# A change to a kernel

A Trainium2 kernel in raw Bass. Each change is traced through the code before it is run; then its result is given, and at the end why.

## The inputs

From the reference program:

~~~python
kernel_name = 'mk_flamingo_gated_d2_seqx_r8_3b70f5'
~~~

The reference program's inputs, by name, type and shape:

~~~text
x: float32 [32, 128, 128]
ctx_1024: float32 [32, 128, 128]
g_xattn: float32 [2]
g_ffn: float32 [2]
L0_xattn_ifgate_w: float32 [16, 384]
L0_xattn_ifgate_b: float32 [16]
L0_xattn_outnorm_w: float32 [128]
L0_ffn_W1: float32 [512, 128]
L0_ffn_b1: float32 [512]
L0_ffn_W2: float32 [128, 512]
L0_ffn_b2: float32 [128]
L1_ffn_gate_weight: float32 [8, 128]
L1_ffn_w1: float32 [8, 512, 128]
L1_ffn_b1: float32 [8, 512]
L1_ffn_w2: float32 [8, 128, 512]
L1_ffn_b2: float32 [8, 128]
~~~

## The kernel

This version passes the check below. Parts that the changes do not touch are left out, as marked.

~~~python
import math
from contextlib import ExitStack
import concourse.bass as bass
import concourse.mybir as mybir
F32 = mybir.dt.float32
BF16 = mybir.dt.bfloat16
I16 = mybir.dt.int16
I32 = mybir.dt.int32
U32 = mybir.dt.uint32
ALU = mybir.AluOpType
ACT = mybir.ActivationFunctionType
AX = mybir.AxisListType.X
P = 128
B = 32
D = 128
NH, DH = 8, 16
HID = 512
NC = HID // P
E = 8
G4 = B // 4
# ... lines 21 to 24 left out
LN_EPS, NORM_EPS, BACKEND_EPS = 1e-5, 1e-6, 5e-5
# ... lines 26 to 39 left out
RADIX = 3.8
LN_R = math.log(RADIX)
UP_W, DIAG_W, MEET_W = 1.079, 0.5395, 1.5
SLACK = 0.41
# ... lines 44 to 51 stand in the diff
        def sb(name, shape, dt=F32):
            return stack.enter_context(nc.sbuf_tensor(name, shape, dt))
        def sem(name):
            return stack.enter_context(nc.semaphore(name))
        xs = sb("xs", [P, B, D])
        cs = sb("cs", [P, B, D])
        xn_w1 = sb("xn_w1", [P, B * D])
        kT_w2 = sb("kT_w2", [P, B * D])
        A = sb("A", [P, 16384])
        Bm = sb("Bm", [P, 14848])
        slab = sb("slab", [P, 2048])
        slab2 = sb("slab2", [P, 512])
        PS = stack.enter_context(nc.psum_tensor("PS", [P, 8, 512], F32))
        xn = xn_w1[:].rearrange("p (b d) -> p b d", b=B)
        kT = kT_w2
        qTm = A[:, 0:8192].rearrange("p (r c) -> p r c", r=2)
        bmask = A[:, 8192:9216].bitcast(BF16).rearrange("p (k h t) -> p k h t", k=4, h=4)
        av = A[:, 10240:12288].rearrange("p (w g t) -> p w g t", w=2, g=G4)
        av_res = A[:, 12288:14336].rearrange("p (w g t) -> p w g t", w=2, g=G4)
        av_cut = A[:, 14336:15360].bitcast(BF16).rearrange("p (w g t) -> p w g t", w=2, g=G4)
# ... lines 72 to 85 left out
        xqi = Bm[:, 8192:10240].bitcast(I16)
        xT2 = A[:, 4800:5824].rearrange("p (s t) -> p s t", s=2)
        less = Bm[:, 12416:12544]
        idw = A[:, 6848:6848 + 2 * LAG + HALF]
        flip = idw[HALF:P, LAG:LAG + HALF]
        dsq = Bm[:, 0:4096].rearrange("p (b j) -> p b j", b=B)
        dd = A[:, QC:QC + NSTEP * QC].rearrange("p (s j) -> p s j", j=QC)
        mins = A[:, 0:NSTEP * QC].rearrange("p (s j) -> p s j", j=QC)
        two_rows = lambda a: A[:, a:a + 2 * QC].bitcast(BF16).rearrange("p (k s j) -> p k s j", k=2, s=2)
        u_t, l_t, m_t = two_rows(6944), two_rows(7072), two_rows(7200)
        zt = A[HALF:P, 7328:7456]
        rr = A[0:B, 7456:7456 + P + 1]
        m64, tot, u64, w64 = (A[0:B, 7600 + P * k:7600 + P * k + P] for k in range(4))
        crossing = A[0:B, 8112:8116]
        rowm = A[0:2 * B, 7600:7600 + P]
        et = A[HALF:P, 7328:7456]
        rt = Bm[:, 4096:4096 + (NSTEP + 1) * RTW].rearrange("p (s w) -> p s w", w=RTW)
        kb = A[:, 8192:8192 + NSTEP * QC].bitcast(BF16).rearrange("p (s j) -> p s j", j=P)
        path = Bm[:, 0:4096].rearrange("p (b j) -> p b j", b=B)
# ... lines 105 to 111 stand in the diff
        w1h = xn_w1[:, 0:2048].bitcast(BF16).rearrange("p (e c t) -> p e c t", e=E, c=NC)
        w1l = xn_w1[:, 2048:4096].bitcast(BF16).rearrange("p (e c t) -> p e c t", e=E, c=NC)
        w2h = kT_w2[:, 0:2048].bitcast(BF16).rearrange("p (e c t) -> p e c t", e=E, c=NC)
        w2l = kT_w2[:, 2048:4096].bitcast(BF16).rearrange("p (e c t) -> p e c t", e=E, c=NC)
        identf = sb("identf", [P, P])
# ... lines 117 to 123 left out
        ones = sb("ones", [P, P])
        selb = slab2[:, 0:256].bitcast(BF16).rearrange("p (k t) -> p k t", k=4)
        pidx = sb("pidx", [P, 8], I32)
        hidx = sb("hidx", [P, 8], I32)
# ... lines 128 to 132 left out
        bns = sb("bns", [P, B, 6])
        lnt = sb("lnt", [P, 8, B])
# ... lines 135 to 138 left out
        tg = sb("tg", [P, 4])
# ... lines 140 to 144 left out
        small_t = sb("small_t", [P, 92])
# ... lines 146 to 165 left out
        pathm = Bm[:, 4096:8192].rearrange("p (b j) -> p b j", b=B)
        hmm = sb("hmm", [P, 2, B])
        selw = A[:, 16000:16384].bitcast(BF16).rearrange("p (k n) -> p k n", k=3)
        eT = sb("eT", [P, 2, B])
        ec = sb("ec", [P, B])
        square = Bm[:, 6656:7680].bitcast(BF16).rearrange("p (b d) -> p b d", b=B // 2)
        cstat = Bm[:, 7680:7776].rearrange("p (b w) -> p b w", w=6)
        cmean = Bm[:, 7776:7808].rearrange("p (b w) -> p b w", w=2)
        wraw = slab[:, 0:2048].rearrange("p (s c) -> p s c", s=4)
        lg = A[:, 15360:15616].rearrange("p (b e) -> p b e", b=B)
        gts = A[:, 15616:15872].rearrange("p (b e) -> p b e", b=B)
        gparts = A[:, 0:384].bitcast(BF16).rearrange("p (g w) -> p g w", g=G4)
        gpT = A[0:96, 384:896].bitcast(BF16)
        b2parts = A[0:96, 896:1152].bitcast(BF16)
# ... lines 180 to 186 stand in the diff
            "pool_step", "dve_step", "act_step",
            "consts_made", "mask_swapped", "small_in", "b2_in", "small_turned", "small_kept", "tg_in_ready", "tg_ready",
            "csq_done", "bn_done", "ln_sqrt", "ln_done", "shift_ready", "ln_half", "q_turned", "c_turned", "q_kept", "k_kept",
            "gates_summed", "gates_kept", "gates_turned", "gates_biased", "gates_capped", "nlf_ready", "cumsum_done", "a_ready", "a_turned",
# ... lines 191 to 194 left out
            "xq_turned", "xqT_kept", "aw_in", "w_scaled", "wq_ready", "wq_turned", "wq_kept",
            "ffn1_done", "gelu_done", "h_scaled", "hq_ready", "b2_added", "ffn2_done", "ffn2_added",
            "less_made", "k_less", "k_moved", "x3_normed", "dsq_act", "x3T_turned", "x3T_kept", "dsum_done", "dsq_ready", "turn_ready", "d_turned", "dist_kept", "rt_ready", "row_done", "min_done", "edge_kept",
# ... lines 198 to 205 stand in the diff
        raw_in = [sem(f"raw_in{c}") for c in range(4)]
        def bank(n, a=0, b=512):
            return PS[:, n, a:b]
        def bankb(n):
            return PS[:, n, 0:256].bitcast(BF16)
        bias_bank_b = PS[:, 6, :].bitcast(BF16)
        def g4(ap, g):
            return ap[:, 4 * g:4 * g + 4]
        def four(ap):
            return ap.rearrange("p (k t) -> p k t", k=4)
        def rep(ap, n):
            return ap.unsqueeze(1).to_broadcast([ap.shape[0], n, ap.shape[1]])
# ... lines 218 to 223 left out
        def spread_out(f):
            return f.rearrange("p (n j) -> p n j", j=4).unsqueeze(3).to_broadcast([P, 8, 4, DH])
        def last(ap, n):
            return ap.unsqueeze(2).to_broadcast([ap.shape[0], ap.shape[1], n])
        def raw_load(sp, n):
            if n >= 4:
                sp.wait_ge(S["raw_turned"], n - 3)
            if n < E:
                dst, src = four(wraw[:, n % 4, :]), m_w1[n].rearrange("(c p) d -> p c d", c=NC)
# ... lines 233 to 239 left out
        def _(sp):
# ... lines 241 to 245 left out
            for c in range(4):
                sp.dma_start(xs[:, 8 * c:8 * c + 8], x[8 * c:8 * c + 8].rearrange("b t d -> t b d")).then_inc(x_in[c], 16)
                sp.dma_start(cs[:, 8 * c:8 * c + 8], ctx_[8 * c:8 * c + 8].rearrange("b t d -> t b d")).then_inc(ctx_in[c], 16)
# ... lines 249 to 263 left out
            for k, blk in enumerate([*range(NS, 3 * NS), *range(NS)]):
                sp.wait_ge(S["bias_added"], k + 1)
                sp.dma_start(out[4 * blk:4 * blk + 4].rearrange("b t d -> t b d"), g4(xs, blk)).then_inc(S["stored"], 16)
            for blk in range(3 * NS, G4):
                sp.wait_ge(S["y_added"], blk * E + (E + 2))
                sp.dma_start(out[4 * blk:4 * blk + 4].rearrange("b t d -> t b d"), g4(xs, blk)).then_inc(S["stored"], 16)
            sp.wait_ge(S["stored"], 16 * G4)
        @block.gpsimd
        def _(pool):
            steps = [0]
            def link(ins):
                steps[0] += 1
                ins.then_inc(S["pool_step"], 1)
                pool.wait_ge(S["pool_step"], steps[0])
# ... lines 278 to 290 left out
            pool.affine_select(out=neg[:], in_=neg[:], compare_op=ALU.is_ge, fill=-BIG, base=0, pattern=line, channel_multiplier=-1).then_inc(S["consts_made"], 1)
# ... lines 292 to 299 left out
            for c in range(4):
                pool.wait_ge(ctx_in[c], 16)
                pool.tensor_copy(vaug[:, 8 * c:8 * c + 8, :, 0:DH].rearrange("p b h w -> p (b h) w"),
                                 cs[:, 8 * c:8 * c + 8, :].rearrange("p b (h w) -> p (b h) w", h=NH)).then_inc(S["vaug_ready"], 1)
# ... lines 304 to 317 left out
            def onto(m):
                pool.tensor_tensor(g4(xs, m), g4(xs, m), four(osq[:, m % 2]), ALU.add).then_inc(S["x2_ready"], 1)
# ... lines 320 to 331 left out
            link(pool.tensor_copy(less, identf[:]))
# ... lines 333 to 335 left out
            pool.wait_ge(S["ln_done"], G4 + 4)
            pool.wait_ge(S["ln_half"], 1)
            pool.wait_ge(S["xq_ready"], 4)
            pool.tensor_tensor(xs[:], xs[:], rep(ab2_b[:], B), ALU.add).then_inc(S["b2_added"], 1)
# ... lines 340 to 343 left out
            link(pool.affine_select(out=own, in_=own, compare_op=ALU.not_equal, fill=1.0, base=0, pattern=line, channel_multiplier=-1))
            pool.affine_select(out=own, in_=own, compare_op=ALU.not_equal, fill=1.0, base=1 - P, pattern=line, channel_multiplier=1).then_inc(S["turn_ready"], 1)
            pool.wait_ge(S["ffn2_done"], G4)
            pool.memset(rt[:, 0, 1:RTW], BIG)
# ... lines 348 to 361 stand in the diff
            b2f = b2blk[:].rearrange("p k d -> p (k d)")
            pool.wait_ge(S["b2_in"], 16 * 12)
            link(pool.tensor_copy(b2parts, b2f))
            pool.tensor_tensor(b2parts[64:96], b2f[64:96], b2parts[64:96], ALU.subtract).then_inc(S["b2_split"], 1)
        @block.scalar
        def _(act):
            steps = [0]
            def link(ins):
                steps[0] += 1
                ins.then_inc(S["act_step"], 1)
                act.wait_ge(S["act_step"], steps[0])
            def ln(n, halves=(0, 1)):
                for h in halves:
                    act.wait_ge(S["bn_done"], 2 * n + h + 1)
                    if n == 1 and h == 0:
                        w = slice(16 * h, 16 * h + 16)
                        link(act.activation(lnt[:, 5, w], lnt[:, 4, w], ACT.Ln, bias=cst[:, 0:1]))
                        act.activation(lnt[:, 7, w], lnt[:, 5, w], ACT.Exp, scale=-0.5).then_inc(S["ln_sqrt"], 1)
                        continue
                    act.activation(lnt[:, 5, 16 * h:16 * h + 16], lnt[:, 4, 16 * h:16 * h + 16], ACT.Sqrt, bias=cst[:, 0:1]).then_inc(S["ln_sqrt"], 1)
            act.sem_inc(S["h_gelu"], 4)
            act.wait_ge(S["tg_in_ready"], 1)
            act.activation(tg[:], tgr[:], ACT.Tanh).then_inc(S["tg_ready"], 1)
            def keep_ctx(g):
                act.wait_ge(S["c_turned"], g + 1)
                act.activation(kT[:, 512 * g:512 * g + 512], bank(2 + g % 2), ACT.Copy).then_inc(S["k_kept"], 1)
# ... lines 388 to 392 left out
            def keep_sums(n):
                act.wait_ge(S["gates_summed"], n + 1)
                act.activation(sums[:, n], bank(4 + n), ACT.Copy).then_inc(S["gates_kept"], 1)
# ... lines 396 to 411 left out
            act.activation(pre, pre, ACT.Tanh, scale=1.0 / GATE_CAP).then_inc(S["gates_capped"], 1)
            act.wait_ge(S["gates_capped"], 1)
            link(act.activation(nlf, pre[:, :, NH:2 * NH], ACT.Exp, scale=-GATE_CAP))
            act.activation(nlf, nlf, ACT.Ln, bias=cst[:, 3:4]).then_inc(S["nlf_ready"], 1)
# ... lines 416 to 420 left out
            for r in range(2):
                for w in range(2):
# ... lines 423 to 426 left out
                    act.activation(fl(av_cut, w), fl(av_res if r else av, w), ACT.Copy).then_inc(S["cut_done"], 1)
            act.wait_ge(S["left_over"], 3)
            act.activation(fl(av_part, 0), fl(av_res, 0), ACT.Identity, scale=pm[:, 4:5]).then_inc(S["part_ready"], 1)
# ... lines 430 to 434 left out
            act.activation(wtmp[:, HID:2 * HID], w2n, ACT.Identity, scale=qs[:, 3:4], bias=cst[:, 2:3]).then_inc(S["w_scaled"], 1)
# ... lines 436 to 440 left out
            def keep_turned(b):
# ... lines 442 to 444 left out
                act.activation(ot[:, b % 2].rearrange("p m t -> p (m t)"), bank(6, 0, 2 * P), ACT.Copy).then_inc(S["ot_kept"], 1)
            def keep(b):
# ... lines 447 to 450 left out
                act.activation(oall[:, b % 16, :].rearrange("p (j w) -> p j w", j=NH), own, ACT.Copy).then_inc(S["o_kept"], 1)
# ... lines 452 to 456 left out
            def roots(m):
# ... lines 458 to 464 left out
                act.activation(f(0), f(2), ACT.Exp, scale=-0.5).then_inc(S["roots_ready"], 1)
            for b in range(B):
                weights_exp(b, 0)
                weights_exp(b, 1)
                if b == 5:
                    act.wait_ge(S["power_ready"], 1)
                    act.activation(pwf[:], iota2[:], ACT.Exp, scale=0.5 * LN_R, bias=cst[:, 4:5]).then_inc(S["powers_made"], 1)
                    act.activation(pwh[:], iota2[:, 0:QC], ACT.Exp, scale=0.5 * LN_R, bias=pm[:, 10:11]).then_inc(S["powers_made"], 1)
# ... lines 473 to 494 left out
            for n in range(2):
                act.wait_ge(S["wq_turned"], n + 1)
                dst = w1q if n == 0 else w2q.rearrange("p c d -> p (c d)")
                act.activation(dst, bankb(5 + n), ACT.Copy).then_inc(S["wq_kept"], 1)
            act.activation(gwarm, cst[:, 0:1], ACT.Gelu)
            def scale_x(c):
                if c >= 2:
                    act.wait_ge(S["ln_done"], G4 + 2 * c - 2)
                w = slice(*XCUTS[c])
                act.activation(xqi[:, w], xn_w1[:, w], ACT.Copy, scale=qs[:, 8:9]).then_inc(S["x_scaled"], 1)
# ... lines 505 to 507 left out
            for nb in range(G4):
                act.wait_ge(S["xq_turned"], nb + 1)
                act.activation(xqT[:, 512 * nb:512 * nb + 512], bankb(nb % 2), ACT.Copy).then_inc(S["xqT_kept"], 1)
                for c in range(NC):
                    act.wait_ge(S["ffn1_done"], NC * nb + c + 1)
                    act.activation(hid[:, c, 512 * nb:512 * nb + 512], bank(2 + c), ACT.Gelu, scale=qs[:, 12:13],
                                   bias=small_t[:, 80 + c:81 + c]).then_inc(S["gelu_done"], 1)
# ... lines 515 to 517 left out
                act.activation(kT[:, 512 * nb:512 * nb + 512], bank(6), ACT.Identity, bias=identf[:, 0:1]).then_inc(S["k_moved"], 1)
            act.preload_act_table_set("sqrt_and_others")
            act.wait_ge(S["scale_ready"], 3)
            for nb in range(G4):
                w = slice(512 * nb, 512 * nb + 512)
                act.activation(hqi[:, :, w], hid[:, :, w], ACT.Copy, scale=qs[:, 16:17]).then_inc(S["h_scaled"], 1)
            ln(2, (0,))
            def norm_column(g):
                act.wait_ge(S["ln_done"], 2 * G4 - 4 + g + 1)
                act.activation(xn[:, 4 * g:4 * g + 4, 0], lnt[:, 6, 4 * g:4 * g + 4], ACT.Copy).then_inc(S["x3_normed"], 1)
            def keep_x3(g):
# ... lines 529 to 531 left out
                act.activation(xT2[:, g % 2, :], bank(g % 2), ACT.Copy, scale=-2.0).then_inc(S["x3T_kept"], 1)
# ... lines 533 to 553 left out
            def pass_edges(e):
                s0, s1 = EACH * e, min(EACH * e + EACH, NSTEP - LAG)
                act.wait_ge(S["row_done"], s1)
                act.activation(rt[HALF:P, s0 + LAG + 1:s1 + LAG + 1, 0], rt[0:HALF, s0 + 1:s1 + 1, QC], ACT.Copy).then_inc(S["edge_kept"], 1)
            def move_codes(m):
                s0 = LAG + MOVE * m
                act.wait_ge(S["code_step"], 2 * (s0 + MOVE))
                act.activation(kb[0:HALF, MOVE * m:MOVE * m + MOVE, QC:P], kb[HALF:P, s0:s0 + MOVE, 0:QC], ACT.Copy).then_inc(S["w_moved"], 1)
# ... lines 562 to 567 left out
            act.activation(zt[:, 0:HALF], PS[0:HALF, 0, 0:HALF], ACT.Copy).then_inc(S["meet_kept"], 1)
            move_codes(MOVES - 2)
            act.wait_ge(S["meet_turned"], 2)
            act.activation(zt[:, HALF:P], PS[0:HALF, 1, 0:HALF], ACT.Copy).then_inc(S["meet_kept"], 1)
            move_codes(MOVES - 1)
            act.wait_ge(S["crossed"], 1)
            act.activation(ee[B:2 * B, HALF:HALF + 1], crossing[:, 3:4], ACT.Copy, scale=MEET_W).then_inc(S["enter_ready"], 1)
            def high(n):
                act.wait_ge(S["raw_turned"], n + 1)
                act.activation(weights(n)[0][:, n % E], four(bank(4 + n % 4)), ACT.Copy).then_inc(S["raw_kept"], 1)
            def rest(n):
                act.wait_ge(S["w_left"], n + 1)
                act.activation(weights(n)[1][:, n % E], four(bank(4 + n % 4)), ACT.Copy).then_inc(S["w_split"], 1)
            for n in range(2 * E + 1):
                if n < 2 * E:
                    high(n)
# ... lines 584 to 603 stand in the diff
                    act.wait_ge(S["h_ready"], blk * (E * NC) + (e * NC + c + 1))
                    b1 = small_t[:, 48 + e * NC + c:49 + e * NC + c]
                    act.activation(hf[:, e % 2, c, :], bank(c), ACT.Gelu_apprx_tanh, bias=b1).then_inc(S["h_gelu"], 1)
# ... lines 607 to 614 stand in the diff
                gelu(blk + 1, 0)
                keep_y(blk, E - 1)
            for e in range(1, E):
                gelu(NS, e)
                if e == 1:
                    act.wait_ge(S["gt_turned"], 1)
                    act.activation(gpT, bias_bank_b[0:96], ACT.Copy).then_inc(S["gt_kept"], 1)
                elif e <= 5:
                    for g in (2 * e - 4, 2 * e - 3):
                        act.wait_ge(S["gb_done"], g + 1)
                        act.activation(gbias[:, 512 * g:512 * g + 512], bank(6 + g % 2), ACT.Copy).then_inc(S["gb_kept"], 1)
            with act.Fori(NS + 1, G4) as blk:
                for e in range(E):
                    gelu(blk, e)
        @block.vector
        def _(dve):
            steps = [0]
            def link(ins):
                steps[0] += 1
                ins.then_inc(S["dve_step"], 1)
                dve.wait_ge(S["dve_step"], steps[0])
            def ts(out, a, s1, s2, op0, op1=ALU.bypass):
                return dve.tensor_scalar(out, a, s1, s2, op0, op1)
            def ln_stats(n, h):
                w = slice(16 * h, 16 * h + 16)
                t = lambda k: lnt[:, k, w]
                dve.tensor_tensor(t(0), bns[:, w, 1], bns[:, w, 4], ALU.add)
                dve.tensor_tensor(t(1), bns[:, w, 1], bns[:, w, 4], ALU.subtract)
                link(dve.tensor_tensor(t(2), bns[:, w, 2], bns[:, w, 5], ALU.add))
                ts(t(3), t(0), 0.5, None, ALU.mult)
                link(dve.tensor_tensor(t(6), t(1), t(1), ALU.mult))
                link(ts(t(6), t(6), 0.25, None, ALU.mult))
                dve.scalar_tensor_tensor(out=t(4), in0=t(2), scalar=1.0 / D, in1=t(6), op0=ALU.mult, op1=ALU.add).then_inc(S["bn_done"], 1)
            def ln_scales(n, h):
                w = slice(16 * h, 16 * h + 16)
                dve.wait_ge(S["ln_sqrt"], 2 * n + h + 1)
                if n == 1 and h == 0:
                    t, y = lnt[:, 1, w], lnt[:, 7, w]
                    link(dve.tensor_tensor(t, y, y, ALU.mult))
                    link(dve.scalar_tensor_tensor(out=t, in0=lnt[:, 4, w], scalar=LN_EPS, in1=t, op0=ALU.add, op1=ALU.mult))
                    link(ts(t, t, -0.5, 1.5, ALU.mult, ALU.add))
                    link(dve.tensor_tensor(y, y, t, ALU.mult))
                else:
                    link(dve.reciprocal(lnt[:, 7, w], lnt[:, 5, w]))
            def ln_apply(h, src, dst, groups=range(4)):
                for b in range(16 * h + 4 * groups[0], 16 * h + 4 * groups[-1] + 4):
                    ins = ts(dst[:, b, :], src[:, b, :], lnt[:, 3, b:b + 1], lnt[:, 7, b:b + 1], ALU.subtract, ALU.mult)
                    if b % 4 == 3:
                        ins.then_inc(S["ln_done"], 1)
# ... lines 664 to 667 left out
            def ln(n, src, dst, src_ready=None):
                for h in range(2):
                    for b in range(16 * h, 16 * h + 16):
                        if src_ready is not None:
                            src_ready(b)
                        ins = dve.bn_stats(bns[:, b, :], src[:, b, :])
                    link(ins)
                    ln_stats(n, h)
                for h in range(2):
                    ln_scales(n, h)
                    ln_apply(h, src, dst)
            def spread(n):
                dve.wait_ge(S["mm_turned"], n + 1)
                link(dve.tensor_reduce(gq[0:2, 0:1], PS[0:2, 7, 0:P], AX, ALU.max))
                ts(gq[0:2, 2:4], identf[0:2, 0:2], gq[0:2, 0:1], None, ALU.mult).then_inc(S["mm_global"], 1)
# ... lines 683 to 727 left out
            for h in range(2):
# ... lines 729 to 733 left out
                if h == 0:
# ... lines 735 to 737 left out
                    dve.tensor_tensor(gw[:, 1, 0:16], small_t[:, 16:32], small_t[:, 32:48], ALU.add).then_inc(S["small_kept"], 1)
# ... lines 739 to 841 left out
            for b in range(B):
# ... lines 843 to 849 left out
                if b == 0:
                    ts(wqb, wtmp, MAGIC, None, ALU.subtract).then_inc(S["wq_ready"], 1)
# ... lines 852 to 868 left out
            def late_norm(m):
# ... lines 870 to 875 left out
                dve.tensor_tensor(g4(xs, m), g4(xs, m), four(t), ALU.add).then_inc(S["x2_ready"], 1)
# ... lines 877 to 1039 left out
            ts(et, PS[0:HALF, 0, 0:P].bitcast(I32), LOG_A, LOG_B, ALU.mult, ALU.add).then_inc(S["track_logged"], 1)
# ... lines 1041 to 1044 left out
            link(dve.tensor_tensor(eT[:, 1, :], eT[:, 0, :], ends[:, 1], ALU.subtract))
            link(ts(eT[:, 1, :], eT[:, 1, :], 0.5, SLACK, ALU.mult, ALU.add))
            ts(ec[:], ec[:], pm[:, 11:12], pm[:, 12:13], ALU.mult, ALU.add).then_inc(S["e_kept"], 1)
            def path_of(g):
                dve.wait_ge(S["far_ready"], g + 1)
                for b in range(4 * g, 4 * g + 4):
                    ins = ts(path[:, b, :], pathm[:, b, :], eT[:, 1, b:b + 1], None, ALU.is_le)
                ins.then_inc(S["path_ready"], 1)
            def add_expanded(g):
                dve.wait_ge(S["expanded"], g + 1)
                dve.scalar_tensor_tensor(out=g4(xs, g), in0=four(bank(1 + g % 2)), scalar=tg[:, 1:2], in1=g4(xs, g),
                                         op0=ALU.mult, op1=ALU.add).then_inc(S["expanded_added"], 1)
            def stats(g):
                dve.wait_ge(S["expanded_added"], g + 1)
# ... lines 1059 to 1085 stand in the diff
                dve.memset(digit[:, k:k + 1], k + 1)
# ... lines 1087 to 1122 stand in the diff
                    dve.tensor_tensor(hl[:, e % 2, c, :], hf[:, e % 2, c, :], hh[:, e % 2, c, :], ALU.subtract).then_inc(S["h_low_dve"], 1)
            def gated_sum(blk, e):
                dve.wait_ge(S["y_ready"], blk * E + (e + 3))
                dve.wait_ge(S["y_added"], blk * E + (e + 2))
                for k in range(4):
                    row = xs[:].rearrange("p b d -> p (b d)")[:, bass.ds(blk * 512 + k * P, P)]
                    gate = gts.rearrange("p b e -> p (b e)")[:, bass.ds(blk * (4 * E) + (k * E + e), 1)]
# ... lines 1130 to 1132 left out
            def late_sum(j, e):
                for k in range(4):
                    if e:
                        dve.wait_ge(S["late_added"], j * (4 * E) + (4 * (e - 1) + k + 1))
                    row = xs[:].rearrange("p b d -> p (b d)")[:, bass.ds(j * 512 + k * P, P)]
                    gate = gts.rearrange("p b e -> p (b e)")[:, bass.ds(j * (4 * E) + (k * E + e), 1)]
                    kept = ykept[:, bass.ds(j * (512 * E) + (e * 512 + k * P), P)]
                    dve.scalar_tensor_tensor(out=row, in0=kept, scalar=gate, in1=row,
                                             op0=ALU.mult, op1=ALU.add).then_inc(S["late_added"], 1)
            def bias_sum(blk):
# ... lines 1143 to 1155 stand in the diff
                    for e in range(1, E + 1):
                        if e % 2:
                            late_sum(j, (half * E + e - 1) // 2)
                        low_parts(blk if e < E else j * 2 + (NS + half + 1), e % E)
                        gated_sum(blk, e - 1)
                    dve.wait_ge(S["gb_kept"], G4)
                    dve.wait_ge(S["y_added"], blk * E + (E + 2))
                    bias_sum(blk)
            dve.wait_ge(S["late_added"], 4 * E * NS)
            for blk in range(NS):
                bias_sum(blk)
            for blk in range(3 * NS, G4):
                bias_sum(blk)
                dve.wait_ge(S["bias_added"], blk + 1)
                for e in range(1, E):
                    low_parts(blk, e)
                    gated_sum(blk, e - 1)
                if blk < G4 - 1:
                    low_parts(blk + 1, 0)
                gated_sum(blk, E - 1)
        @block.tensor
        def _(pe):
# ... lines 1178 to 1180 left out
            def spread(n):
                pe.wait_ge(S["mm_ready"], n + 1)
                pe.transpose(PS[0:2, 7, 0:P], mm[:, 0:2], identf[:]).then_inc(S["mm_turned"], 1)
                pe.wait_ge(S["mm_global"], n + 1)
                pe.matmul(bank(7, P, P + 2), ones[0:2, :], gq[0:2, 2:4], start=True, stop=True).then_inc(S["mm_spread"], 1)
            pe.sem_inc(S["y_ready"], 2)
# ... lines 1187 to 1192 left out
            pe.transpose(bank(6, 84, 92), gw_n, identf[0:8, 0:8]).then_inc(S["small_turned"], 1)
# ... lines 1194 to 1201 left out
            def turn_x(g):
                pe.wait_ge(S["ln_done"], g + 1)
# ... lines 1204 to 1399 left out
            for q in range(2):
                rows = slice(HALF * q, HALF * q + HALF)
                pe.wait_ge(S["row_done"], HALF + LAG * q)
                pe.transpose(PS[0:HALF, q, 0:HALF], rt[rows, HALF + LAG * q, 1:RTW], identf[rows, rows]).then_inc(S["meet_turned"], 1)
# ... lines 1404 to 1408 left out
            def turn_weights(n):
                pe.wait_ge(raw_in[n % 4], 16 * (n // 4 + 1))
                if n >= 4:
                    pe.wait_ge(S["w_split"], n - 3)
                for c in range(NC):
                    ins = pe.matmul(bank(4 + n % 4, P * c, P * c + P), wraw[:, n % 4, P * c:P * c + P], identf[:],
# ... lines 1415 to 1426 left out
            pe.transpose(PS[0:HALF, 0, 0:HALF], ee[:, 1:HALF + 1], identf[0:2 * B, 0:2 * B])
            pe.transpose(PS[0:HALF, 0, HALF:P], ee[:, 0:HALF], identf[0:2 * B, 0:2 * B]).then_inc(S["e_turned"], 1)
            pe.wait_ge(S["track_logged"], 1)
# ... lines 1430 to 1459 stand in the diff
                    pe.wait_ge(S["h_gelu"], blk * (E * NC) + (e * NC + c + 1))
# ... lines 1461 to 1468 stand in the diff
                    if isinstance(blk, int) and blk < NS:
                        pe.wait_ge(S["h_low_pool"], blk * (E * NC) + (e * NC + c + 1))
                    else:
                        pe.wait_ge(S["h_low_dve"], blk * (E * NC) + (e * NC + c + 1 - NS * E * NC))
                    for k in range(4):
                        o = bank(4 + e % 2, P * k, P * k + P)
                        t = slice(P * k, P * k + P)
# ... lines 1476 to 1486 stand in the diff
                    ins = pe.transpose(bias_bank_b[0:96, P * g:P * g + P], gparts[:, g, :], identb[:])
                ins.then_inc(S["gt_turned"], 1)
            def gated_bias(g):
                if g == 0:
                    pe.wait_ge(S["gt_kept"], 1)
                    pe.wait_ge(S["b2_split"], 1)
                if g >= 2:
# ... lines 1494 to 1500 stand in the diff
                hidden(blk + 1, 0)
                outputs(blk, E - 1)
            for e in range(1, E):
                hidden(NS, e)
# ... lines 1505 to 1507 left out
                outputs(NS, e - 1)
                if e == 1:
                    turn_gates()
            hidden(NS + 1, 0)
            outputs(NS, E - 1)
            with pe.Fori(NS + 1, G4 - 1) as blk:
                for e in range(1, E):
                    hidden(blk, e)
                    outputs(blk, e - 1)
                hidden(blk + 1, 0)
                outputs(blk, E - 1)
# ... lines 1519 to 1543 left out
~~~

## The check

Each version is built for the chip and then run in the instruction-level simulator with its race detector on. The run must end, and the outputs must be finite and agree with the reference within bounds. A version can fail by a data race, a semaphore race, a deadlock, NaN or inf, wrong values, a read of memory that it has not written, or a refusal by the build. The simulator fills memory that was never written with NaN and refuses most reads of bytes that still belong to an earlier tile. The race detector takes semaphore waits and drains, with what follows from them, as order. Queue order serves between TensorE's matmuls and transposes, except in the row-tile case below; on another engine it does not order a compute instruction's write after an earlier compute instruction's read, whatever the distance. It also counts as data races, when nothing orders them, two engines on one PSUM bank and 32-partition quadrant, reads included; two matmuls from different row tiles of one tiling mode into one bank and quadrant; and two Pool instructions in which different Q7 cores both read or both write the same 16 partitions, the cores being counted from each operand's start partition. A wait on an engine's compute instruction covers its earlier compute instructions. Most reads of SBUF or PSUM bytes last written under another tensor's name are refused, padding included.

## Change 1, to the kernel above

~~~diff
--- before.py
+++ after.py
@@ -44,8 +44,10 @@
 LOG_A = 2.0 / (2.0 ** 23 * math.log2(RADIX))
 LOG_B = 2.0 * (HALF - 0.5 + (0.043 - 127.0) / math.log2(RADIX))
 XCUTS = [(512, 1024), (1024, 2048), (2048, 3072), (3072, 4096)]
+SEARCH_AT = 36
 SHIFT = [31] + [29 - 2 * n for n in range(15)] + [0]
 ROUNDS = len(SHIFT)
+COUNT_AT = {SEARCH_AT + (16 * n + 2) // 3: n for n in range(ROUNDS)}
 NS = 2
 def program(nc, x, ctx_, g_x, g_f, if_w, if_b, on_w, a_w1, a_b1, a_w2, a_b2, gate_w, m_w1, m_b1, m_w2, m_b2, out):
     with ExitStack() as stack:
@@ -105,7 +107,7 @@
         x4 = A[:, 0:4096].rearrange("p (b d) -> p b d", b=B)
         x4h = A[:, 4096:6144].bitcast(BF16)
         x4l = A[:, 6144:8192].bitcast(BF16)
-        x4f = A[:, 8192:9216].rearrange("p (s t) -> p s t", s=2)
+        x4f = Bm[:, 8192:12288].rearrange("p (g t) -> p g t", g=G4)
         hf = A[:, 9216:13312].rearrange("p (s c t) -> p s c t", s=2, c=NC)
         hh = A[:, 9216:13312].bitcast(BF16).rearrange("p (s c t w) -> p s c t w", s=2, c=NC, w=2)[:, :, :, :, 1]
         hl = A[:, 13312:15360].bitcast(BF16).rearrange("p (s c t) -> p s c t", s=2, c=NC)
@@ -180,7 +182,7 @@
         sel = sb("sel", [P, 16])
         seli = sb("seli", [P, 16], U32)
         key, ones32, step = (seli[:, k:k + 1] for k in range(3))
-        cand, digit = seli[:, 4:7], seli[:, 8:11]
+        cand, digit, base = seli[:, 4:7], seli[:, 8:11], seli[:, 12:15]
         ykept = Bm[:, 0:NS * 4096]
         gbias = Bm[:, NS * 4096:(NS + 1) * 4096]
         S = {n: sem(n) for n in (
@@ -198,8 +200,8 @@
             "power_ready", "powers_made", "code_step", "w_moved", "meet_turned", "meet_kept", "meet_done", "meet_step", "crossed", "enter_ready", "track_logged",
             "track_done", "e_turned", "e_kept", "far_ready", "path_ready", "expanded", "expanded_added",
             "raw_turned", "raw_kept", "w_left", "w_split",
-            "x4_turned", "x4_kept", "x4_split", "logits_done", "count_ready", "count_all", "gates_ready", "late_added", "bias_added", "gb_kept",
-            "b2_split", "gh_ready", "gl_ready", "gt_turned", "gt_kept", "gb_done", "gb_added", "h_ready", "h_gelu", "h_low_pool", "h_low_dve", "y_ready",
+            "x4_scales", "x4_even", "x4_odd", "logits_kept", "x4_turned", "x4_kept", "x4_split", "logits_done", "count_ready", "count_all", "late_added", "bias_added", "gb_kept",
+            "b2_split", "gl_ready", "gt_turned", "gt_kept", "gb_done", "h_ready", "h_gelu", "h_low_pool", "h_low_dve", "y_ready",
             "y_added", "stored")}
         x_in = [sem(f"x_in{c}") for c in range(4)]
         ctx_in = [sem(f"ctx_in{c}") for c in range(4)]
@@ -348,14 +350,20 @@
             link(pool.memset(rt[:, :, 0:1], BIG))
             pool.memset(rr[:, 0:1], BIG)
             pool.memset(rt[0:HALF, 0, 0:1], 0.0).then_inc(S["rt_ready"], 1)
-            for g in range(G4):
+            def split_x4(g):
                 pool.wait_ge(S["x4_kept"], g + 1)
                 w = slice(512 * g, 512 * g + 512)
-                pool.tensor_tensor(x4l[:, w], x4f[:, g % 2, :], x4h[:, w], ALU.subtract).then_inc(S["x4_split"], 1)
+                pool.tensor_tensor(x4l[:, w], x4f[:, g], x4h[:, w], ALU.subtract).then_inc(S["x4_split"], 1)
             def low(blk, e, c):
                 pool.wait_ge(S["h_gelu"], blk * (E * NC) + (e * NC + c + 5))
                 pool.tensor_tensor(hl[:, e % 2, c, :], hf[:, e % 2, c, :], hh[:, e % 2, c, :], ALU.subtract).then_inc(S["h_low_pool"], 1)
-            with pool.Fori(0, NS) as blk:
+            split_x4(0)
+            for e in range(E):
+                for c in range(NC):
+                    low(0, e, c)
+                if e:
+                    split_x4(e)
+            with pool.Fori(1, NS) as blk:
                 for e in range(E):
                     for c in range(NC):
                         low(blk, e, c)
@@ -584,20 +592,19 @@
                 if n >= 1:
                     rest(n - 1)
             act.wait_ge(S["e_kept"], 1)
-            for g in range(G4):
+            def far(g):
                 for b in range(4 * g, 4 * g + 4):
                     ins = act.activation(pathm[:, b, :], iota2[:], ACT.Abs, bias=ec[:, b:b + 1])
                 ins.then_inc(S["far_ready"], 1)
-            ln(3, (0,))
-            for g in range(G4):
-                if g == 3:
-                    ln(3, (1,))
+            def x4_odd(g):
+                act.wait_ge(S["x4_scales"], g // 2 + 1)
+                for b in range(4 * g, 4 * g + 4):
+                    ins = act.activation(x4[:, b, :], xs[:, b, :], ACT.Identity, scale=lnt[:, 7, b:b + 1], bias=lnt[:, 1, b:b + 1])
+                ins.then_inc(S["x4_odd"], 1)
+            def x4_keep(g):
                 act.wait_ge(S["x4_turned"], g + 1)
-                if g >= 2:
-                    act.wait_ge(S["logits_done"], g - 1)
-                    act.wait_ge(S["x4_split"], g - 1)
-                act.activation(x4f[:, g % 2, :], bank(6 + g % 2), ACT.Copy)
-                act.activation(x4h[:, 512 * g:512 * g + 512], bank(6 + g % 2), ACT.Copy).then_inc(S["x4_kept"], 1)
+                act.activation(x4h[:, 512 * g:512 * g + 512], bank(6 + g % 2), ACT.Copy)
+                act.activation(x4f[:, g], bank(6 + g % 2), ACT.Copy).then_inc(S["x4_kept"], 1)
             def gelu(blk, e):
                 act.wait_ge(S["y_ready"], blk * E + (e + 1))
                 for c in range(NC):
@@ -607,8 +614,25 @@
             def keep_y(blk, e):
                 act.wait_ge(S["y_ready"], blk * E + (e + 3))
                 act.activation(ykept[:, bass.ds(blk * (512 * E) + e * 512, 512)], bank(4 + e % 2), ACT.Copy).then_inc(S["y_added"], 1)
+            for g in range(7):
+                far(g)
+            x4_odd(1)
+            x4_keep(0)
+            x4_keep(1)
+            far(7)
             gelu(0, 0)
-            with act.Fori(0, NS) as blk:
+            x4_odd(3)
+            for e in range(1, E):
+                gelu(0, e)
+                if e <= 3:
+                    x4_keep(2 * e)
+                    x4_keep(2 * e + 1)
+                keep_y(0, e - 1)
+                if e <= 2:
+                    x4_odd(2 * e + 3)
+            gelu(1, 0)
+            keep_y(0, E - 1)
+            with act.Fori(1, NS) as blk:
                 for e in range(1, E):
                     gelu(blk, e)
                     keep_y(blk, e - 1)
@@ -1059,27 +1083,57 @@
                 for b in range(4 * g, 4 * g + 4):
                     ins = dve.bn_stats(bns[:, b, :], xs[:, b, :])
                 return ins
-            for g in range(G4):
-                path_of(g)
-                if g >= 1:
-                    add_expanded(g - 1)
-                if g >= 2:
-                    ins = stats(g - 2)
-                if g == 5:
-                    link(ins)
-                    ln_stats(3, 0)
-                if g == 6:
-                    ln_scales(3, 0)
-            ln_apply(0, xs, x4)
-            add_expanded(7)
-            stats(6)
-            link(stats(7))
-            ln_stats(3, 1)
-            ln_scales(3, 1)
-            ln_apply(1, xs, x4)
-            dve.wait_ge(S["logits_done"], G4)
+            def x4_scales(p):
+                w = slice(8 * p, 8 * p + 8)
+                t = lambda k: lnt[:, k, w]
+                dve.tensor_tensor(t(0), bns[:, w, 1], bns[:, w, 4], ALU.add)
+                dve.tensor_tensor(t(1), bns[:, w, 1], bns[:, w, 4], ALU.subtract)
+                link(dve.tensor_tensor(t(2), bns[:, w, 2], bns[:, w, 5], ALU.add))
+                ts(t(3), t(0), 0.5, None, ALU.mult)
+                link(dve.scalar_tensor_tensor(out=t(6), in0=t(1), scalar=0.25, in1=t(1), op0=ALU.mult, op1=ALU.mult))
+                link(dve.scalar_tensor_tensor(out=t(4), in0=t(2), scalar=1.0 / D, in1=t(6), op0=ALU.mult, op1=ALU.add))
+                link(ts(t(4), t(4), LN_EPS, None, ALU.add))
+                ts(t(6), t(4), -0.5, None, ALU.mult)
+                link(ts(t(7).bitcast(I32), t(4).bitcast(I32), -0.5, 1597463007.0, ALU.mult, ALU.add))
+                for _ in range(3):
+                    link(dve.tensor_tensor(t(5), t(7), t(7), ALU.mult))
+                    link(dve.tensor_tensor(t(5), t(5), t(6), ALU.mult))
+                    link(dve.scalar_tensor_tensor(out=t(7), in0=t(5), scalar=1.5, in1=t(7), op0=ALU.add, op1=ALU.mult))
+                dve.scalar_tensor_tensor(out=t(1), in0=t(3), scalar=-1.0, in1=t(7), op0=ALU.mult, op1=ALU.mult).then_inc(S["x4_scales"], 1)
+            def x4_even(g):
+                for b in range(4 * g, 4 * g + 4):
+                    ins = ts(x4[:, b, :], xs[:, b, :], lnt[:, 3, b:b + 1], lnt[:, 7, b:b + 1], ALU.subtract, ALU.mult)
+                ins.then_inc(S["x4_even"], 1)
             lgf = lg.rearrange("p b e -> p (b e)")
-            link(dve.tensor_copy(lgf, bank(3, 0, B * E)))
+            def keep_logits(g):
+                dve.wait_ge(S["logits_done"], g + 1)
+                ins = dve.tensor_copy(lgf[:, 4 * E * g:4 * E * g + 4 * E], bank(6 + g % 2, 0, 4 * E))
+                ins.then_inc(S["logits_kept"], 1)
+            path_of(0)
+            path_of(1)
+            for p in range(G4 // 2):
+                add_expanded(2 * p)
+                if p >= 2:
+                    add_expanded(2 * p + 1)
+                stats(2 * p)
+                if p < 2:
+                    add_expanded(2 * p + 1)
+                link(stats(2 * p + 1))
+                x4_scales(p)
+                dve.wait_ge(S["x4_scales"], p + 1)
+                x4_even(2 * p)
+                if p == 0:
+                    for g in range(2, 6):
+                        path_of(g)
+                elif p == 1:
+                    path_of(6)
+                    path_of(7)
+                if p >= 1:
+                    keep_logits(2 * p - 2)
+                    keep_logits(2 * p - 1)
+            keep_logits(G4 - 2)
+            keep_logits(G4 - 1)
+            dve.wait_ge(S["logits_kept"], G4)
             dve.memset(key, 0)
             dve.memset(ones32, 0xFFFFFFFF)
             for k in range(3):
@@ -1087,36 +1141,43 @@
             link(dve.memset(cand, 0))
             def count(k):
                 return dve.tensor_scalar(selw[:, k, :], lgf, cand[:, k:k + 1].bitcast(F32), None, ALU.is_lt, ALU.add, accum_out=sel[:, k:k + 1])
-            def round_start(n):
-                w = 3 if 0 < n < ROUNDS - 1 else 1
-                if n:
-                    link(dve.scalar_tensor_tensor(out=cand[:, 0:w], in0=digit[:, 0:w], scalar=SHIFT[n], in1=key.to_broadcast([P, w]),
-                                                  op0=ALU.logical_shift_left, op1=ALU.bitwise_xor))
-                for k in range(w):
+            digits = lambda n: 3 if 0 < n < ROUNDS - 1 else 1
+            def start_counts(n):
+                for k in range(digits(n)):
                     ins = count(k)
                 ins.then_inc(S["count_ready"], 1)
+            def next_base(n):
+                w = digits(n)
+                return dve.scalar_tensor_tensor(out=base[:, 0:w], in0=digit[:, 0:w], scalar=SHIFT[n], in1=key.to_broadcast([P, w]),
+                                                op0=ALU.logical_shift_left, op1=ALU.bitwise_xor)
             def round_end(n):
-                dve.wait_ge(S["count_all"], n + 1)
+                w = digits(n)
                 if n == 0:
+                    dve.wait_ge(S["count_all"], 1)
                     link(ts(sel[:, 4:5], bank(7, 0, 1), KTH - 1.0, None, ALU.is_gt))
                     link(dve.copy_predicated(key, sel[:, 4:5].bitcast(U32), ones32))
+                    link(next_base(1))
+                    link(dve.tensor_copy(cand[:, 0:3], base[:, 0:3]))
                     return
-                w = 1 if n == ROUNDS - 1 else 3
+                if n < ROUNDS - 1:
+                    link(next_base(n + 1))
+                dve.wait_ge(S["count_all"], n + 1)
                 link(dve.tensor_scalar(sel[:, 8:8 + w], bank(7, 0, w), KTH - 1.0, None, ALU.is_le, ALU.add, accum_out=sel[:, 4:5]))
                 link(ts(step, sel[:, 4:5], float(1 << SHIFT[n]), None, ALU.mult))
+                if n < ROUNDS - 1:
+                    v = digits(n + 1)
+                    dve.tensor_tensor(cand[:, 0:v], base[:, 0:v], step.to_broadcast([P, v]), ALU.bitwise_xor)
                 link(dve.tensor_tensor(key, key, step, ALU.bitwise_xor))
             def gates():
                 link(dve.scalar_tensor_tensor(out=gts, in0=lg, scalar=key.bitcast(F32), in1=lg, op0=ALU.is_ge, op1=ALU.mult))
-                ts(gts, gts, tg[:, 3:4], None, ALU.mult).then_inc(S["gates_ready"], 1)
-                dve.wait_ge(S["gates_ready"], 1)
+                link(ts(gts, gts, tg[:, 3:4], None, ALU.mult))
                 by_group = gts.rearrange("p (g k) e -> p g (k e)", g=G4)
                 dve.tensor_copy(gparts[:, :, 0:32], by_group)
-                dve.tensor_copy(gparts[:, :, 64:96], by_group).then_inc(S["gh_ready"], 1)
-                dve.wait_ge(S["gh_ready"], 1)
+                link(dve.tensor_copy(gparts[:, :, 64:96], by_group))
                 dve.tensor_tensor(gparts[:, :, 32:64], by_group, gparts[:, :, 0:32], ALU.subtract).then_inc(S["gl_ready"], 1)
             def search(n):
                 round_end(n)
-                round_start(n + 1)
+                start_counts(n + 1)
             def low_parts(blk, e):
                 for c in range(NC):
                     dve.wait_ge(S["h_gelu"], blk * (E * NC) + (e * NC + c + 5))
@@ -1143,13 +1204,12 @@
                 rows = slice(512 * blk, 512 * blk + 512) if isinstance(blk, int) else bass.ds(blk * 512, 512)
                 row = xs[:].rearrange("p b d -> p (b d)")[:, rows]
                 dve.tensor_tensor(row, row, gbias[:, rows], ALU.add).then_inc(S["bias_added"], 1)
-            round_start(0)
-            for n in range(NS * E):
+            start_counts(0)
+            for n in range(ROUNDS - 1):
                 search(n)
-            low_parts(NS, 0)
             round_end(ROUNDS - 1)
             gates()
-            dve.wait_ge(S["gates_ready"], 1)
+            low_parts(NS, 0)
             with dve.Fori(0, NS) as j:
                 for half in range(2):
                     blk = j * 2 + (NS + half)
@@ -1430,30 +1490,35 @@
             logs = et.rearrange("p (w c b) -> p w c b", w=2, c=2)
             pe.matmul(PS[0:HALF, 3, 0:2 * B], identf[HALF:P, HALF:P], logs[:, :, 0], start=True, stop=True)
             pe.matmul(PS[HALF:P, 3, 0:2 * B], flip, logs[:, :, 1], start=True, stop=True).then_inc(S["e_turned"], 1)
-            for g in range(G4):
+            pe.wait_ge(S["w_split"], 2 * E)
+            def expand(g):
                 pe.wait_ge(S["path_ready"], g + 1)
-                if g >= 2:
-                    pe.wait_ge(S["expanded_added"], g - 1)
+                if g >= 4:
+                    pe.wait_ge(S["logits_kept"], g - 3)
+                n = 2 + g if g in (2, 3) else 6 + g % 2
                 for k in range(4):
                     b = 4 * g + k
-                    ins = pe.matmul(bank(1 + g % 2, P * k, P * k + P), path[:, b, :], cs[:, b, :], start=True, stop=True)
+                    ins = pe.matmul(bank(n, P * k, P * k + P), path[:, b, :], cs[:, b, :], start=True, stop=True)
                 ins.then_inc(S["expanded"], 1)
-            pe.wait_ge(S["w_split"], 2 * E)
-            for g in range(G4 + 1):
-                if g < G4:
-                    pe.wait_ge(S["ln_done"], 3 * G4 - 4 + g + 1)
-                    if g >= 2:
-                        pe.wait_ge(S["x4_kept"], g - 1)
-                    for k in range(4):
-                        ins = pe.transpose(bank(6 + g % 2, P * k, P * k + P), x4[:, 4 * g + k, :], identf[:])
-                    ins.then_inc(S["x4_turned"], 1)
-                if g >= 1:
-                    pe.wait_ge(S["x4_kept"], g)
-                    for k in range(4):
-                        b = 4 * (g - 1) + k
-                        ins = pe.matmul(bank(3, E * b, E * b + E), x4f[:, (g - 1) % 2, P * k:P * k + P], small_t[:, 84:92], start=True, stop=True)
-                    ins.then_inc(S["logits_done"], 1)
-            pe.wait_ge(S["x4_split"], G4)
+            def turn_x4(g):
+                pe.wait_ge(S["x4_odd" if g % 2 else "x4_even"], g // 2 + 1)
+                pe.wait_ge(S["expanded_added"], min(g + 3, G4) if g >= 2 else g + 1)
+                for k in range(4):
+                    ins = pe.transpose(bank(6 + g % 2, P * k, P * k + P), x4[:, 4 * g + k, :], identf[:])
+                ins.then_inc(S["x4_turned"], 1)
+            def logits(g):
+                pe.wait_ge(S["x4_kept"], g + 1)
+                for k in range(4):
+                    b = 4 * g + k
+                    ins = pe.matmul(bank(6 + g % 2, E * k, E * k + E), x4f[:, g, P * k:P * k + P], small_t[:, 84:92], start=True, stop=True)
+                ins.then_inc(S["logits_done"], 1)
+            expand(0)
+            expand(1)
+            turn_x4(0)
+            turn_x4(1)
+            expand(2)
+            expand(3)
+            pe.wait_ge(S["x4_split"], 1)
             def hidden(blk, e):
                 xw = slice(512 * blk, 512 * blk + 512) if isinstance(blk, int) else bass.ds(blk * 512, 512)
                 for c in range(NC):
@@ -1461,8 +1526,10 @@
                     pe.matmul(bank(c), w1h[:, e, c, :], x4h[:, xw], start=True, stop=False)
                     pe.matmul(bank(c), w1h[:, e, c, :], x4l[:, xw], start=False, stop=False)
                     pe.matmul(bank(c), w1l[:, e, c, :], x4h[:, xw], start=False, stop=True).then_inc(S["h_ready"], 1)
-                    if isinstance(blk, int) and blk * E + e < ROUNDS and c == (1 if blk or e else 2):
-                        counts(blk * E + e)
+                    if isinstance(blk, int):
+                        counts(blk, 8 * e + c)
+                        if blk == e == 0 and c >= 2:
+                            logits(c - 2)
             def outputs(blk, e):
                 pe.wait_ge(S["y_added"], blk * E + (e + 1))
                 for c in range(NC):
@@ -1476,11 +1543,18 @@
                         pe.matmul(o, hh[:, e % 2, c, t], w2h[:, e, c, :], start=(c == 0 and k == 0), stop=False, skip_group_check=True)
                         pe.matmul(o, hh[:, e % 2, c, t], w2l[:, e, c, :], start=False, stop=False, skip_group_check=True)
                         ins = pe.matmul(o, hl[:, e % 2, c, t], w2h[:, e, c, :], start=False, stop=(c == NC - 1), skip_group_check=True)
-                ins.then_inc(S["y_ready"], 1)
-            def counts(n):
-                w = 1 if n in (0, ROUNDS - 1) else 3
-                pe.wait_ge(S["count_ready"], n + 1)
-                pe.matmul(bank(7, 0, w), ones[:], sel[:, 0:w], start=True, stop=True).then_inc(S["count_all"], 1)
+                    if c == NC - 1:
+                        ins.then_inc(S["y_ready"], 1)
+                    if isinstance(blk, int):
+                        counts(blk, 8 * e + 8 + 4 + c)
+                        if blk == 0 and e <= 2 and c in (1, 2):
+                            logits(2 * e + 1 + c)
+            def counts(blk, place):
+                n = COUNT_AT.get(8 * E * blk + place)
+                if n is not None:
+                    w = 1 if n in (0, ROUNDS - 1) else 3
+                    pe.wait_ge(S["count_ready"], n + 1)
+                    pe.matmul(bank(7, 0, w), ones[:], sel[:, 0:w], start=True, stop=True).then_inc(S["count_all"], 1)
             def turn_gates():
                 pe.wait_ge(S["gl_ready"], 1)
                 for g in range(G4):
@@ -1494,7 +1568,29 @@
                     pe.wait_ge(S["gb_kept"], g - 1)
                 pe.matmul(bank(6 + g % 2), gpT[:, P * g:P * g + P], b2parts, start=True, stop=True).then_inc(S["gb_done"], 1)
             hidden(0, 0)
-            for blk in range(NS):
+            expand(4)
+            expand(5)
+            hidden(0, 1)
+            turn_x4(2)
+            turn_x4(3)
+            outputs(0, 0)
+            expand(6)
+            expand(7)
+            hidden(0, 2)
+            turn_x4(4)
+            turn_x4(5)
+            outputs(0, 1)
+            hidden(0, 3)
+            turn_x4(6)
+            turn_x4(7)
+            outputs(0, 2)
+            for e in range(4, E):
+                hidden(0, e)
+                outputs(0, e - 1)
+            pe.wait_ge(S["x4_split"], G4)
+            hidden(1, 0)
+            outputs(0, E - 1)
+            for blk in range(1, NS):
                 for e in range(1, E):
                     hidden(blk, e)
                     outputs(blk, e - 1)
~~~

### Trace

1. The hunks, in order.
   - Constants: SEARCH_AT = 36, and COUNT_AT maps places to search rounds.
   - x4f moves from A[8192:9216] (two slots) to Bm[8192:12288] (eight groups).
   - seli gets `base` at columns 12:15.
   - Semaphores: x4_scales, x4_even, x4_odd and logits_kept are new; gates_ready, gh_ready and gb_added go.
   - Pool: split_x4(g) is spread over block 0 of the low parts.
   - ACT: far, x4_odd and x4_keep replace ln(3) and the keep loop, mixed with gelu and keep_y of block 0.
   - DVE: x4_scales per pair of groups, x4_even, keep_logits from banks 6/7, a new order of path_of/add_expanded/stats, and `base` computed ahead in the search.
   - PE: expand(g) into banks 6, 7, 4, 5, 6, 7, 6, 7; turn_x4 and logits into banks 6/7; both interleaved with hidden and outputs; counts by place.

2. x4f in Bm[8192:12288]. Does it meet ykept or gbias? ykept is Bm[0:8192], so they are disjoint. gbias is exactly the same range. gbias is written by ACT after `gb_done`, which PE raises in block NS, after its own `pe.wait_ge(S["x4_split"], G4)` and after all logits matmuls. Pool's and PE's reads of x4f are therefore ordered before that write. The older xqi and any tail of rt are consumed before e_kept, as far as the printed lines show; some of them are left out.

3. ykept against path. keep_y(0, e) writes Bm[512e:512e+512], the bytes of path group e, and expand(e) reads that group on PE. keep_y(0,0) waits y_ready >= 3, set by outputs(0,0), and expand(0) lies earlier on PE. For e=6 the writer needs outputs(0,6), and expand(6) lies before hidden(0,2). The y_ready wait covers each read.

4. `base` = seli[:, 12:15] lies inside 16 columns. next_base(1) is linked before the copy to cand. In later rounds base is written and linked before cand is formed. step is read by both XORs after a link. The cand write without its own link is followed by a linked DVE instruction, whose wait covers it. No unwritten base column is read: digits(n+1) never exceeds what next_base(n+1) wrote.

5. Count places. Round 0 is at 36, which is outputs(0,3), c=0 (24+12). Round 1 is at 36+18//3 = 42, which is hidden(0,5), c=2. The last is 36+258//3 = 122; for block 1 that is 58, hidden(1,7), c=2. All 17 are reachable when every place is congruent to a value c in 0..3 of one of the two forms; hidden uses 8e+0..3 and outputs uses 8e+12..15, so residues 0..3 and 4..7 are both covered. No round is lost.

6. PE waits for progress. turn_x4(0) needs x4_even 1 and expanded_added 1; DVE gives both in p=0. turn_x4(1) needs x4_odd 1, which ACT makes after x4_scales 1. expand(4) needs logits_kept 1; logits(0) runs at hidden(0,0), c=2, and DVE keeps it at p=1 after add_expanded(2) and (3), whose expands precede hidden(0,0). turn_x4(2) needs expanded_added 5, given at p=2 after expand(4). expand(6) needs logits_kept 3; logits(2) runs in outputs(0,0), c=1, after ACT's x4_keep(2). expand(7), turn_x4(5) and turn_x4(7) follow likewise. No cycle appears.

7. Which bank does each expansion's reader use? expand writes `bank(n, ...)` with `n = 2 + g if g in (2, 3) else 6 + g % 2`: banks 6, 7, 4, 5, 6, 7, 6, 7. The reader is add_expanded, printed as `in0=four(bank(1+g % 2))`. Does a hunk alter it? The DVE hunk begins at line 1059, inside stats, and the preceding hunk ends on the ACT side. So add_expanded stays as it is and reads bank 1 for even g and bank 2 for odd g.

8. The values follow. add_expanded(0) waits expanded >= 1, then adds tg times what bank 1 last held (old transposes or matmul results) to xs. The expansion in bank 6 is never added and turn_x4(0) overwrites it. Banks 1 and 2 were written earlier under the same name PS, so a refused read is not indicated. The outputs would be wrong.

9. Does anything order these reads against PE's new use of banks 1 and 2? Trace add_expanded(2), at p=1. It waits only `expanded` >= 3. After expand(2) and expand(3), PE passes `pe.wait_ge(S["x4_split"], 1)` and runs hidden(0,0), whose c=1 matmuls write bank(1), all 128 partitions. x4_split 1 comes from Pool after x4_kept 1, from ACT's x4_keep(0), after x4_turned 1; ACT before it waited x4_scales 1, raised in p=0. None of these contains add_expanded(2). PE's largest expanded_added wait so far is 2, from turn_x4(1), covering groups 0 and 1. The hidden wait is on h_gelu, seeded with 4 by `act.sem_inc(S["h_gelu"], 4)`; it does not name DVE. The one hidden line left out cannot be read.

10. So DVE's read of bank 1 in add_expanded(2) is unordered with PE's write of bank 1 in hidden(0,0), c=1. add_expanded(3) on bank 2 against c=2 is the same. Later, add_expanded(4), released by expand(4), reads bank 1 while hidden(0,1) writes it and ACT's gelu may read it. The Trainium skill's PSUM page states that two engines in one bank and quadrant at once collide, even at disjoint columns, so a semaphore must keep them apart.

11. Remaining places. turn_x4(g) into banks 6/7 waits counts that would protect the expansions had they been read there; `min(g + 3, G4)` for g=2 gives 5, for g=6 gives 8. logits(g) overwrites bank 6+g%2 only after x4_kept g+1, whose increment is on ACT's second read and covers the first. counts use bank 7 only after count_ready, which follows logits_kept 8. These close.

12. Weighing. One root, the unchanged bank(1+g % 2), gives stale values with certainty and an access to banks 1 and 2 that nothing orders against hidden's matmuls. With the race detector on, the unordered access is expected to be met during the run, before outputs are compared. The forecast is a data race, with wrong values next if the missing order went unreported.

Verdict before the run: it fails with a data race (chance of passing: 3 in 100).

### Result

The version failed with a data race.

~~~text
PsumBankConflict: PSUM bank conflict (core 0): PE WRITE(PS) and the earlier DVE READ(PS) both use PSUM bank 1, partitions 0-31, and nothing orders them: the earlier instruction is DVE instruction #965 and engine PE is only synchronized with DVE instructions through #956.
Prior Instruction I-3566 : DVE TensorScalarPtr wait:S[expanded]>=3 out=[dt.float32@xs_set+1024:[[4096, 128], [1, 512]]] in=[dt.float32@PS_set+512:[[4096, 128], [1, 512]], dt.float32@tg_set+1:[[4, 128], [1, 1]], dt.float32@xs_set+1024:[[4096, 128], [1, 512]]] op0=AluOpType.mult reverse0=False op1=AluOpType.add reverse1=False apply_transpose=False is_tensor_scalar_addr=False is_scalar_tensor_tensor=True is_tensor_tensor_scan=False negate_second_output=False  update:S[expanded_added]++1
Current Instruction I-7715 :  PE Matmult wait:S[h_gelu]>=2 out=[dt.float32@PS_set+512:[[4096, 128], [1, 512]]] in=[dt.bfloat16@A_set+8192:[[32768, 128], [1, 512]], dt.bfloat16@xn_w1_set+128:[[8192, 128], [1, 128]]] start_tensor_calc=True stop_tensor_calc=False tile_size=(128, 128) tile_position=(0, 0) 
~~~

## Trying a fix

Steps 7 to 10 found it: instruction I-3566 is `add_expanded(2)`, reading bank 1 while `expand(2)` writes bank 4, and I-7715 is hidden's c=1 matmul. PE knows DVE only through #956; the read is #965. The reader must name the writer's bank. Beyond that, `turn_x4(6)` and `turn_x4(7)` overwrite logits before `keep_logits(4)` and `keep_logits(5)`, lacking a `logits_kept` wait.

~~~diff
--- before.py
+++ after.py
@@ -1077,5 +1077,5 @@
             def add_expanded(g):
                 dve.wait_ge(S["expanded"], g + 1)
-                dve.scalar_tensor_tensor(out=g4(xs, g), in0=four(bank(1 + g % 2)), scalar=tg[:, 1:2], in1=g4(xs, g),
+                dve.scalar_tensor_tensor(out=g4(xs, g), in0=four(bank(2 + g if g in (2, 3) else 6 + g % 2)), scalar=tg[:, 1:2], in1=g4(xs, g),
                                          op0=ALU.mult, op1=ALU.add).then_inc(S["expanded_added"], 1)
             def stats(g):
@@ -1504,4 +1504,6 @@
                 pe.wait_ge(S["x4_odd" if g % 2 else "x4_even"], g // 2 + 1)
                 pe.wait_ge(S["expanded_added"], min(g + 3, G4) if g >= 2 else g + 1)
+                if g >= 6:
+                    pe.wait_ge(S["logits_kept"], g - 1)
                 for k in range(4):
                     ins = pe.transpose(bank(6 + g % 2, P * k, P * k + P), x4[:, 4 * g + k, :], identf[:])
~~~

Each expansion is now read from its own bank, and the `expanded_added` waits protect it before a transpose, `outputs(0, 0)` or `outputs(0, 1)` reuses that bank. The added waits ask for 5 and 6 kept logits. `logits(4)` and `logits(5)` run in `outputs(0, 1)`, and DVE keeps both at p=3 without needing a later turn, so no cycle forms. What remains is a hazard in left-out lines or a numeric slip in the new scales. Chance of passing: 82 in 100.

The patched version passed the check.

The run confirms that the version with both hunks passes; it was not run on a chip. The patch cures the fault: the expansions are read where `expand` wrote them, and the turns of groups 6 and 7 follow the reads of logits 4 and 5. It gives up only the freedom of those two turns to run ahead of `keep_logits`. No run tested either hunk alone, so the need for the `logits_kept` waits rests on the code.

## Why change 1 failed

Two engines on one PSUM bank and quadrant need order, reads included. The message and the Trainium skill's PSUM page agree on it. In the passing kernel the `ln_done` waits before the x4 transposes covered all bank 1/2 reads ahead of `hidden`.

The second fault, which no run showed, falls under the same rule: a quadrant of a bank may be written again only when the write is ordered after the other engine's reads there. Here that reader is `keep_logits`, and `x4_even` and `expanded_added` are raised before it.

A chip would be harmed too. The page gives `PSUM_COLLISION` when the accesses overlap, and by the code the expansion is never added even when they do not (not run).

The trace in hindsight. The forecast of a data race was right, by the right cause: step 7 found the unchanged reader, and step 9 named the reported pair.

Step 11, "These close", is false. `turn_x4(6)` waits for `expanded_added` 8 and `x4_even` 4, both raised in p=3 before `keep_logits(4)` reads bank 6; `turn_x4(7)` and `keep_logits(5)` share this on bank 7, where the wait is for `x4_odd` 4. The patched version waits for `logits_kept` 5 and 6 there (that fault was not run alone). Step 12, "One root", falls with it.

Step 9, "The one hidden line left out", is false: that line is the printed `h_gelu` wait, and the message confirms its value 2.

Step 2 rested partly on left-out lines for the older uses of Bm. The first result settles the missing order on bank 1; the wrong values of step 8 stay not run.

To carry over. When a change moves a PSUM result to other banks, compare the bank expression of each reader with the writer's. For banks that several kinds of result share, check that each overwrite is ordered, directly or through other waits, after the other engines' reads of the same quadrants, here `keep_logits` before `turn_x4`.
